# A change to a kernel

A Trainium2 kernel in raw Bass. Each change is traced through the code before it is run; then its result is given, and at the end why.

## The inputs

From the reference program:

~~~python
kernel_name = 'mk_macaron_d1_jaxref_r4_1d1b89'
~~~

The reference program's inputs, by name, type and shape:

~~~text
L0_attn_x: float32 [4, 1024, 256]
L0_attn_Wq: float32 [256, 256]
L0_attn_Wk: float32 [256, 256]
L0_attn_Wv: float32 [256, 256]
L0_attn_Wa: float32 [256, 512]
L0_attn_Wg: float32 [256, 256]
L0_attn_Wo: float32 [256, 256]
L0_attn_ln1_scale: float32 [256]
L0_attn_ln1_bias: float32 [256]
L0_attn_W1: float32 [256, 1024]
L0_attn_b1: float32 [1024]
L0_attn_W2: float32 [1024, 256]
L0_attn_b2: float32 [256]
L0_attn_ln2_scale: float32 [256]
L0_attn_ln2_bias: float32 [256]
L0_ffn_gate_w: float32 [256, 8]
L0_ffn_gate_b: float32 [8]
L0_ffn_w1: float32 [8, 256, 1024]
L0_ffn_b1: float32 [8, 1024]
L0_ffn_w2: float32 [8, 1024, 256]
L0_ffn_b2: float32 [8, 256]
~~~

## The kernel

This version passes the check below. Parts that the changes do not touch are left out, as marked.

~~~python
from contextlib import ExitStack
import concourse.bass as bass
from concourse import mybir
F32 = mybir.dt.float32
F32R = mybir.dt.float32r
BF16 = mybir.dt.bfloat16
I32 = mybir.dt.int32
ALU = mybir.AluOpType
ACT = mybir.ActivationFunctionType
AX = mybir.AxisListType.X
P = 128
BATCH, SEQ, D, F = 4, 1024, 256, 1024
N = BATCH * SEQ
NE, CAP = 8, 160
SLOTS = NE * CAP
KD, KF = D // P, F // P
NT = N // P
BT = 512
# ... lines 19 to 24 stand in the diff
GE = 4
NG = NE // GE
GT = GE * CAP // P
GS = GE * CAP
QT = 2
QW = QT * P
RE, IM, KK, VV, GG, QQ = range(6)
NPR = 6
WE = KD * F + KF * D
# ... lines 34 to 40 left out
STEPS = (
    (2, "load_z", 0), (-1, "wo", 0), (0, "read", 4), (-2, "down", 1), (-2, "gelu", 7), (-1, "load_quarter", 0),
# ... lines 43 to 71 left out
class Chain:
    def __init__(self, eng, sem):
        self.eng, self.sem, self.base, self.n = eng, sem, 0, 0
    def step(self, ins):
        ins.then_inc(self.sem, 1)
        self.n += 1
        return self.n
    def after(self, n=None):
        n = self.n if n is None else n
        self.eng.wait_ge(self.sem, self.base + n)
    def link(self, ins):
        self.step(ins)
        self.after()
# ... lines 85 to 89 left out
        self.turn = i + c // 2
# ... lines 91 to 104 left out
def norm_rows(nc, out, x, mean, rstd):
    return nc.vector.tensor_scalar(out, x, mean, rstd, ALU.subtract, ALU.mult)
def macaron_kernel(nc, x, wq, wk, wv, wa, wg, wo, ln1_s, ln1_b, w1, b1, w2, b2, ln2_s, ln2_b,
                   gate_w, gate_b, ew1, eb1, ew2, eb2, out):
    x_mid = nc.dram_tensor("x_mid", [N, D], F32, kind="Internal").ap()
    z_mid = nc.dram_tensor("z_mid", [N, D], F32, kind="Internal").ap()
    xf = x.rearrange("b s d -> (b s) d")
    outf = out.rearrange("b s d -> (b s) d")
    ctx = ExitStack()
    with ctx:
# ... lines 115 to 121 stand in the diff
            desc=sb("desc", [P, NE], F32),
            first_slot=sb("first_slot", [P, NE], F32),
            tile_no=sb("tile_no", [P, ST], F32),
            tok_t=sb("tok_t", [P, NT], F32),
            tok_p=sb("tok_p", [P, 1], F32),
            not_first=sb("not_first", [P, NE, NT], F32),
            gate_w=sb("gate_w_sb", [P, KD, NE], F32), gate_b=sb("gate_b_sb", [P, NE], F32),
            eb=sb("eb", [NE * KF, P], F32), eb2r=sb("eb2r", [NE * KD, P], F32),
            b1t=sb("b1t", [P, NE * KF], F32), b2t=sb("b2t", [P, NE * KD], F32),
            eps_in=sb("eps_in", [P, ST], F32), eps_ln=sb("eps_ln", [P, ST], F32),
# ... lines 132 to 137 stand in the diff
        w1_h, w1_l = sb("w1_h", [P, KD, F], F32R), sb("w1_l", [P, KD, F], F32R)
        w2_h, w2_l = sb("w2_h", [P, KF, D], F32R), sb("w2_l", [P, KF, D], F32R)
        ring0 = sb("ring0", [P, WE], F32)
        dense = dict(w_in_h=w_in_h, w_in_l=w_in_l, wo_f=wo_f, w1_h=w1_h, w1_l=w1_l,
# ... lines 142 to 153 stand in the diff
        sems = ctx.enter_context(Semaphores(nc))
        def sb(name, shape, dt):
            return ctx.enter_context(nc.sbuf_tensor(f"{name}_{turn}", shape, dt))
        def sem(name):
            return sems.new(f"{name}_{turn}")
        ring = [ring0] + [sb(f"ring{s}", [P, WE], F32) for s in range(1, GE)]
        xg = sb("xg", [P, ST, D], F32)
        xn = sb("xn", [P, 2, D], F32)
        xdt = sb("xdt", [P, KD, SLOTS], F32)
        hid = sb("hid", [P, 2, KF, CAP], F32)
        eot = sb("eot", [P, KD, GS], F32)
        xo = sb("xo", [P, GT, D], F32)
# ... lines 166 to 184 left out
        if first:
            xc = [sb(f"xc{k}", [P, JT, D], F32) for k in range(RB)]
            xs = [xg[:, k * JT:(k + 1) * JT, :] for k in range(2)]
            xso = hot[:].rearrange("p t n -> p (t n)").bitcast(F32)[:, 0:GT * D].rearrange("p (t d) -> p t d", d=D)
            sto, mvo = sb("sto", [P, ST, 6], F32), sb("mvo", [P, ST, 2], F32)
            rso = sb("rso", [P, ST], F32)
            xt = [hid[:, k].rearrange("p m n -> p (m n)")[:, 0:KD * BT].rearrange("p (k n) -> p k n", k=KD)
                  for k in range(2)]
        made = sem("made")
# ... lines 194 to 199 stand in the diff
        w_in = [sem(f"w_in{k}") for k in range(GE)]
        raw_in = [sem(f"raw_in{k}") for k in range(RB)]
        raw_hi = sem("raw_hi")
        raw_done = sem("raw_done")
# ... lines 204 to 247 left out
        def raw_pieces():
            hi, lo = dense["w_in_h"], dense["w_in_l"]
            wa, wk, wv, wg, wq, wo, w1, w2 = dense_src
            for half in range(2):
                c = slice(half * D, (half + 1) * D)
                yield wa[:, c].rearrange("(k p) n -> p k n", p=P), hi[:, :, c], lo[:, :, c]
            for at, w in ((KK, wk), (VV, wv), (GG, wg), (QQ, wq)):
                c = slice(at * D, (at + 1) * D)
                yield w.rearrange("(k p) n -> p k n", p=P), hi[:, :, c], lo[:, :, c]
            for part in range(2):
                c = slice(part * F // 2, (part + 1) * F // 2)
                yield w1[:, c].rearrange("(k p) n -> p k n", p=P), dense["w1_h"][:, :, c], dense["w1_l"][:, :, c]
            for part in range(2):
                c = slice(part * KF // 2, (part + 1) * KF // 2)
                yield (w2[part * F // 2:(part + 1) * F // 2, :].rearrange("(k p) n -> p k n", p=P),
                       dense["w2_h"][:, c, :], dense["w2_l"][:, c, :])
        pieces = list(raw_pieces()) if first else []
        def raw_view(n):
            shape = pieces[n][1].shape
            return xc[n % RB][:].rearrange("p a b -> p (a b)")[:, 0:shape[1] * shape[2]].rearrange(
                "p (k n) -> p k n", k=shape[1])
        @block.sync
        def _(sp):
            if first:
                sp.dma_start(cst["gate_w"][:], gate_w.rearrange("(k p) e -> p k e", p=P)).then_inc(gp_in, 16)
# ... lines 273 to 278 stand in the diff
                        sp.wait_ge(tp_ready, KD * (n - RB + 1))
# ... lines 280 to 285 stand in the diff
                    sp.wait_ge(down_ready, KD * (e - GE + 1))
                sp.dma_start(w1_of(s), ew1[e].rearrange("(k p) f -> p k f", p=P)).then_inc(w_in[s], 16)
                sp.dma_start(w2_of(s), ew2[e].rearrange("(m p) d -> p m d", p=P)).then_inc(w_in[s], 16)
                if first and e == GE - 1:
                    sp.wait_ge(tp_ready, NB * KD)
                    for k in range(RB):
                        sp.wait_ge(z_kept[k], 16 * (NB // RB))
                    wo = dense_src[5]
                    sp.dma_start(dense["wo_f"][:], wo.rearrange("(k p) n -> p k n", p=P)).then_inc(wo_in, 16)
# ... lines 295 to 300 stand in the diff
            own = Chain(pool, gps)
            if first:
                def put(t, pattern, base=0, rows=0):
                    own.step(nc.gpsimd.iota(t, pattern=pattern, base=base, channel_multiplier=rows,
                                            allow_small_or_imprecise_dtypes=True))
                own.step(nc.gpsimd.memset(cst["ident"][:], 0.0))
# ... lines 307 to 318 left out
                own.after()
                own.step(nc.gpsimd.affine_select(out=cst["ident"][:], in_=cst["ident"][:], compare_op=ALU.not_equal,
# ... lines 321 to 327 left out
                for n in range(NB):
                    js = slice(n % 2 * JT, (n % 2 + 1) * JT)
                    pool.wait_ge(x_in[n % RB], 16 * (n // RB) + 16)
                    if n >= 2:
                        pool.wait_ge(xs_kept[n % 2], 16 * (n // 2))
                    nc.gpsimd.tensor_tensor(xs[n % 2], xc[n % RB][:],
                                            cst["ln2b"][:].unsqueeze(1).to_broadcast([P, JT, D]),
                                            ALU.add).then_inc(xs_ready, 1)
# ... lines 336 to 361 left out
            if first:
                for k in range(RB):
                    pool.wait_ge(z_kept[k], 16 * (NB // RB))
            for a in range(ST):
                if first:
                    pool.wait_ge(ovar, a + 1)
                    own.link(nc.gpsimd.tensor_tensor(rso[:, a:a + 1], mvo[:, a, 1:2], cst["eps_in"][:, 0:1], ALU.add))
# ... lines 369 to 371 left out
                    scatter(a, dst, xso, scattered)
                    pool.wait_ge(xo_ready, a + 1)
                    scatter(a, z_rows, xo, z_scattered)
                else:
                    pool.wait_ge(xo_ready, a + 1)
                    scatter(a, dst, xo, scattered)
            for k in range(GT):
                pool.wait_ge(scattered[k], 16 * NG)
                if first:
                    pool.wait_ge(z_scattered[k], 16 * NG)
        @block.vector
        def _(v):
            own = Chain(v, dve)
# ... lines 385 to 391 stand in the diff
                def row_stats(n):
                    js = range(n % 2 * JT, (n % 2 + 1) * JT)
                    v.wait_ge(x_in[n % RB], 16 * (n // RB) + 16)
                    if n >= 2:
                        v.wait_ge(xn_ready, n - 1)
                    for t, j in enumerate(js):
                        own.step(V.bn_stats(st[:, j, :], xc[n % RB][:, t, :]))
                    own.after()
# ... lines 400 to 404 left out
                def row_norm(n):
# ... lines 406 to 408 left out
                    for t in range(JT):
                        j = n % 2 * JT + t
                        ins = norm_rows(nc, xc[n % RB][:, t, :], xc[n % RB][:, t, :], mv[:, j, 0:1], rs[:, j:j + 1])
                    ins.then_inc(xn_ready, 1)
                def row_logits(n):
# ... lines 414 to 416 left out
                    V.tensor_tensor(cst["logits"][:, n * JT:(n + 1) * JT, :], lg, gb, ALU.add).then_inc(lg_done, 1)
# ... lines 418 to 432 left out
            V.tensor_tensor(r8[0], lg, wide(top), ALU.subtract).then_inc(shifted, 1)
# ... lines 434 to 478 left out
            own.step(V.scalar_tensor_tensor(ids[0][:], ids[0][:], float(P), ids[2][:], ALU.subtract, ALU.add))
            V.tensor_copy(idx_g[:], ids[1][:]).then_inc(idx_ready, 1)
            own.link(V.tensor_tensor(gate[:], lst[:, 2, :], lst[:, 3, :], ALU.add))
            own.step(V.tensor_copy(idx_s[:], ids[0][:]))
            own.link(V.tensor_tensor(gate[:], gate[:], lst[:, 4, :], ALU.add))
            own.link(V.tensor_scalar(gate[:], gate[:], 0.5, None, ALU.mult))
            for n, tiles in enumerate(BATCHES):
# ... lines 486 to 488 left out
                own.after()
# ... lines 490 to 496 left out
                for a in tiles:
                    if a >= XB:
                        v.wait_ge(gtp_ready, a - XB + 1)
                    norm_rows(nc, xn[:, a % XB, :], xg[:, a, :], mv[:, a, 0:1],
# ... lines 501 to 511 stand in the diff
                if a >= GT:
                    v.wait_ge((z_scattered if first else scattered)[k], 16)
                if not first:
                    V.scalar_tensor_tensor(xo[:, k, :], bank[6 + a % 2][:, 0:D], gate[:, a:a + 1], xg[:, a, :],
                                           ALU.mult, ALU.add).then_inc(xo_ready, 1)
                    continue
                V.scalar_tensor_tensor(xo[:, k, :], bank[6 + a % 2][:, 0:D], gate[:, a:a + 1], xg[:, a, :],
                                       ALU.mult, ALU.add).then_inc(xo_made, 1)
# ... lines 520 to 524 left out
                V.tensor_tensor(xso[:, k, :], xo[:, k, :], cst["ln2b"][:], ALU.add).then_inc(xso_ready, 1)
# ... lines 526 to 529 left out
        def _(act):
            S = nc.scalar
            if first:
                for n in range(NB):
                    rows = slice(n * BT, (n + 1) * BT)
                    act.wait_ge(xs_ready, n + 1)
                    act.dma_start(dst[rows, :].rearrange("(j p) d -> p j d", p=P), xs[n % 2]).then_inc(xs_kept[n % 2], 16)
                    act.wait_ge(xn_ready, n + 1)
                    act.dma_start(z_rows[rows, :].rearrange("(j p) d -> p j d", p=P),
                                  xc[n % RB][:]).then_inc(z_kept[n % RB], 16)
                    for d in range(KD):
                        act.wait_ge(tp_ready, KD * n + d + 1)
                        S.activation(xt[n % 2][:, d, :], bank[4 * (n % 2) + d][:], ACT.Copy).then_inc(xt_ready, 1)
            act.wait_ge(shifted, 1)
            S.activation(r8[2], r8[0], ACT.Exp).then_inc(exped, 1)
            def turn_in(a):
                act.wait_ge(gtp_ready, a + 1)
                S.activation(xdt[:, :, a * P:(a + 1) * P],
                             bank[6 + a % 2][:, 0:KD * P].rearrange("p (k n) -> p k n", k=KD),
                             ACT.Copy).then_inc(xdt_ready, 1)
            def up(e):
                for m in range(KF):
                    b = m % 4
                    act.wait_ge(up_ready[b], 2 * e + m // 4 + 1)
                    S.activation(hid[:, e % 2, m, :], bank[b][:, 0:CAP], ACT.Gelu_apprx_tanh,
                                 bias=cst["b1t"][:, e * KF + m:e * KF + m + 1]).then_inc(gelu_done[b], 1)
            def down(e):
                if e >= GE:
                    act.wait_ge(otp_ready, -(-(e - GE + 1) * CAP // P))
                for d in range(KD):
                    act.wait_ge(down_ready, e * KD + d + 1)
                    S.activation(eot[:, d, slots(e)], bank[4 + d][:, 0:CAP], ACT.Identity,
                                 bias=cst["b2t"][:, e * KD + d:e * KD + d + 1]).then_inc(eo_done, 1)
# ... lines 563 to 567 left out
        def _(pe):
            T = nc.tensor
            ident = cst["ident"]
            if first:
# ... lines 572 to 574 left out
                T.transpose(bank[4][:, NE * KF:NE * (KF + KD)], cst["eb2r"][:],
                            ident[0:NE * KD, 0:NE * KD]).then_inc(bt_ready, 1)
# ... lines 577 to 603 left out
            T.matmul(bank[3][:, NT * NE:2 * NT * NE], cst["ones"][:], m2, start=True, stop=True).then_inc(count_ready, 1)
# ... lines 605 to 617 left out
            def up(e):
# ... lines 619 to 623 left out
                for m in range(KF):
# ... lines 625 to 627 left out
                    for k in range(KD):
                        ins = T.matmul(bank[b][:, 0:CAP], w1_of(s)[:, k, m * P:(m + 1) * P],
                                       xdt[:, k, e * CAP:(e + 1) * CAP], start=k == 0, stop=k == KD - 1)
                    ins.then_inc(up_ready[b], 1)
            def down(e):
# ... lines 633 to 636 left out
                for d in range(KD):
                    for m in range(KF):
                        ins = T.matmul(bank[4 + d][:, 0:CAP], w2_of(e % GE)[:, m, d * P:(d + 1) * P],
                                       hid[:, e % 2, m, :], start=m == 0, stop=m == KF - 1)
                    ins.then_inc(down_ready, 1)
            def turn_out(a):
                pe.wait_ge(eo_done, KD * (-(-(a + 1) * P // CAP)))
                if a > 1:
                    pe.wait_ge(xo_made if first else xo_ready, a - 1)
                else:
                    pe.wait_ge(xdt_ready, ST)
                c = slice(a % GT * P, (a % GT + 1) * P)
# ... lines 649 to 657 stand in the diff
        def sb(name, shape, dt=F32):
            return ctx.enter_context(nc.sbuf_tensor(name, shape, dt))
        def sem(name):
# ... lines 661 to 667 stand in the diff
        kv = [sb(f"kv{k}", [P, KD, BT]) for k in range(2)]
        qg = [sb(f"qg{k}", [P, KD, BT]) for k in range(2)]
        ta, tb, tg, tc, td = (sb(f"t_{k}", [P, KD, BT]) for k in "abgcd")
        carry = sb("carry", [P, KD, 3])
# ... lines 672 to 678 stand in the diff
        ht_h, ht_l = sb("ht_h", [P, KF, QW], F32R), sb("ht_l", [P, KF, QW], F32R)
# ... lines 680 to 686 stand in the diff
        tiny, quarter, minus_one = sb("tiny", [P, 1]), sb("quarter", [P, 1]), sb("minus_one", [P, JT])
        spare, spare_v = sb("spare", [P, 3]), sb("spare_w", [P, 1])
        stq = [sb(f"stq{k}", [P, QT, 6]) for k in range(3)]
        shq = [sb(f"shq{k}", [P, QT]) for k in range(2)]
        mvq = [sb(f"mvq{k}", [P, QT, 2]) for k in range(3)]
        rsq = [sb(f"rsq{k}", [P, QT]) for k in range(3)]
        proj = bank[0:2]
        upb = bank[2:4]
        turn_n, turn_x, o_attn, o_ffn = bank[4:8]
        par_in, par_ready, ring_in = sem("par_in"), sem("par_ready"), sem("ring_in")
        dve, actc, gps = sem("dve_own"), sem("act_own"), sem("gps_own")
        z_in = [sem(f"z_in{k}") for k in range(3)]
        xr_in = [sem(f"xr_in{k}") for k in range(2)]
        o_stored = sem("o_stored")
        zh_ready = sem("zh_ready")
        proj_ready = [sem(f"proj_ready{k}") for k in range(2)]
# ... lines 703 to 711 left out
        n_ready, nt_ready, yf_ready, yt_ready = sem("n_ready"), sem("nt_ready"), sem("yf_ready"), sem("yt_ready")
# ... lines 713 to 717 left out
        def wait(eng, s, value):
            if not isinstance(value, int) or value > 0:
                eng.wait_ge(s, value)
        def is_first(b):
            return isinstance(b.i, int) and b.c == 0
        def steps(b, n):
            for k, name, j in STEPS:
                if n is None or 0 <= n + k < NB:
                    yield name, b.plus(k), j
        def run(eng, do, own, per):
            def go(b, n):
                for name, at, j in steps(b, n):
                    if name in do:
                        do[name](at, j)
# ... lines 732 to 738 left out
        def _(sp):
            def load_z(b, j):
                rows = z_mid[b.n * BT:(b.n + 1) * BT, :].rearrange("(j p) d -> p j d", p=P)
                if b.n >= 3:
# ... lines 743 to 757 stand in the diff
                wait(sp, x_ready, 2 * b.n - 1 + q)
                sp.dma_start(xr[q][:], xrows).then_inc(xr_in[q], 16)
            run(sp, dict(load_z=load_z, load_quarter=load_quarter), Chain(sp, gps), 0)
            sp.dma_start(ring0[:, 0:KD * F].rearrange("p (k f) -> p k f", k=KD),
                         ew1[0].rearrange("(k p) f -> p k f", p=P)).then_inc(ring_in, 16)
            sp.dma_start(ring0[:, KD * F:WE].rearrange("p (m d) -> p m d", m=KF),
                         ew2[0].rearrange("(m p) d -> p m d", p=P)).then_inc(ring_in, 16)
            sp.wait_ge(ring_in, 32)
        @block.gpsimd
        def _(pool):
# ... lines 768 to 775 left out
            own.after()
            G.memset(rsq[0][:], 0.0).then_inc(par_ready, 1)
            def power(rs, mv, eps, n, done, shift=None):
                own.step(G.tensor_tensor(rs[:], mv[:, :, 1], cst[eps][:, 0:n], ALU.add))
# ... lines 780 to 803 left out
        def _(v):
# ... lines 805 to 807 left out
            def stats(src, st, mv, n, done):
                for t in range(n):
                    own.step(V.bn_stats(st[:, t, :], src(t)))
                own.after()
                V.memset(spare_v[:], 0.0)
                for t in range(n):
                    ins = V.bn_aggr(mv[:, t, :], st[:, t, :])
                    if t < n - 1:
                        own.step(ins)
# ... lines 817 to 823 stand in the diff
                                             ALU.subtract))
                for k in range(KD):
                    v.wait_ge(zh_ready, b.n * KD + (k + 1))
                    V.tensor_tensor(zt_l[:, k, :], proj[k][:], zt_h[:, k, :].bitcast(F32),
                                    ALU.subtract).then_inc(proj_read[k], 1)
            def fold(b, j):
# ... lines 830 to 832 left out
                at = 1 + 3 * h
                if i == 1:
                    v.wait_ge(proj_read[0], use + (at + 2))
                    v.wait_ge(proj_ready[1], use + (at + 2))
                    V.tensor_tensor(k, k, proj[1][:], ALU.mult).then_inc(proj_read[1], 1)
                if i == 2:
                    v.wait_ge(proj_read[0], use + (at + 3))
                    v.wait_ge(proj_ready[1], use + (at + 3))
                    V.tensor_tensor(g, g, proj[1][:], ALU.mult).then_inc(proj_read[1], 1)
            def bits(t):
                return t.bitcast(I32)
            def size(b, j):
                for h in range(KD):
                    v.wait_ge(squares, b.n * 2 + (h + 1))
                    V.tensor_tensor(ta[:, h, :], ta[:, h, :], tb[:, h, :], ALU.add).then_inc(m2_ready, 1)
# ... lines 848 to 850 left out
            def denominator(b, j):
                own.after()
                for h in range(KD):
                    v.wait_ge(rho, b.n * 2 + (h + 1))
                    V.tensor_tensor(tc[:, h, :], tc[:, h, :], ta[:, h, :], ALU.add).then_inc(den_done, 1)
            def tangent(b, h):
                v.wait_ge(inverted, b.n * 2 + (h + 1))
                own.step(V.tensor_tensor(td[:, h, :], tc[:, h, :], tb[:, h, :], ALU.mult))
                V.tensor_tensor(tb[:, h, :], im[:, h, :], tb[:, h, :], ALU.mult).then_inc(im_used, 1)
                v.wait_ge(im_used, b.n * 2 + (h + 1))
                V.scalar_tensor_tensor(tb[:, h, :], td[:, h, :], 2.0, tb[:, h, :], ALU.subtract,
                                       ALU.mult).then_inc(t_done, 1)
            def phase(b, j):
                for h in range(KD):
                    first = 0.0 if b.par == 0 else carry[:, h, 0:1]
                    v.wait_ge(angle, b.n * 2 + (h + 1))
                    V.tensor_tensor_scan(td[:, h, :], tb[:, h, :], tb[:, h, :], first, ALU.add,
                                         ALU.add).then_inc(phi, 1)
            def whole(b, j):
                for h in range(KD):
                    v.wait_ge(rounded, b.n * 2 + (h + 1))
                    V.scalar_tensor_tensor(tb[:, h, :], td[:, h, :], TURN, bits(tc[:, h, :]), ALU.mult,
                                           ALU.subtract).then_inc(frac, 1)
# ... lines 874 to 887 left out
            def scan(b, part):
                k = kv[b.par]
                out, src = (k, ta) if part == 0 else (ta, tb)
                own.after()
                for h in hs:
                    first = 0.0 if b.par == 0 else carry[:, h, 1 + part:2 + part]
                    own.step(V.tensor_tensor_scan(out[:, h, :], tg[:, h, :], src[:, h, :], first, ALU.mult, ALU.add))
            def rotate(b, j):
                k = kv[b.par]
                own.after()
                if b.par == 0:
                    own.step(V.tensor_copy(carry[:, :, 1:2], k[:, :, BT - 1:BT]))
                    own.step(V.tensor_copy(carry[:, :, 2:3], ta[:, :, BT - 1:BT]))
                    own.after()
                own.step(V.tensor_tensor(k[:], k[:], td[:], ALU.mult))
                own.step(V.tensor_tensor(ta[:], ta[:], tc[:], ALU.mult))
            def gated(b, part):
                k, g = kv[b.par], qg[b.par]
                if part == 0:
                    own.after()
                    V.tensor_tensor(k[:], k[:], ta[:], ALU.add).then_inc(rotated, 1)
                    v.wait_ge(rotated, b.n + 1)
                    wait(v, wo_ready, b.n * 2)
                    V.tensor_tensor(yo[:], k[:], g[:], ALU.mult).then_inc(yg_done, 2)
            def mix_stats(b, q):
                quarter_no = b.n * 2 + q
                v.wait_ge(wo_ready, quarter_no + 1)
                v.wait_ge(z_in[b.n % 3], b.n // 3 * 16 + 16)
                wait(v, nt_ready, quarter_no)
                V.tensor_tensor(vn[:], o_attn[:].rearrange("p (t d) -> p t d", t=QT), zb[b.n % 3][:, q * QT:(q + 1) * QT, :],
                                ALU.add).then_inc(o_attn_read, 1)
                v.wait_ge(o_attn_read, quarter_no + 1)
                wait(v, rstd[0], quarter_no)
                stats(lambda t: vn[:, t, :], stq[0], mvq[0], QT, var[0])
            def mix_split(b, q):
# ... lines 923 to 929 stand in the diff
                pair = slice(2 * m, 2 * m + 2)
                V.tensor_tensor(ht_l[:, pair, :], hf[m % 2][:], ht_h[:, pair, :].bitcast(F32),
                                ALU.subtract).then_inc(h_split, 1)
            def out_stats(b, q):
                quarter_no = b.n * 2 + q
                o = o_ffn[:].rearrange("p (t d) -> p t d", t=QT)
                v.wait_ge(down_ready, quarter_no + 1)
                stats(lambda t: o[:, t, :], stq[1], mvq[1], QT, var[1])
                v.wait_ge(var[1], quarter_no + 1)
                wait(v, o_stored, quarter_no * 16)
                wait(v, x3_ready, quarter_no)
                for t in range(QT):
                    ins = V.scalar_tensor_tensor(xo[:, t, :], o[:, t, :], mvq[1][:, t, 0:1], ln2s_b[:],
                                                 ALU.subtract, ALU.mult)
# ... lines 944 to 946 left out
            def out_norm(b, q):
                quarter_no = b.n * 2 + q
                v.wait_ge(o_ffn_read, quarter_no + 1)
                v.wait_ge(rstd[1], quarter_no + 1)
# ... lines 951 to 957 left out
                v.wait_ge(x_ready, quarter_no + 1)
                wait(v, rstd[2], quarter_no)
                stats(lambda t: xo[:, t, :], stq[2], mvq[2], QT, var[2])
            def logits(b, q):
                v.wait_ge(lgq_ready, b.n * 2 + (q + 1))
                V.tensor_tensor(cst["logits"][:, bass.ds(b.n * JT + q * QT, QT), :],
                                turn_x[:, 0:QT * NE].rearrange("p (t e) -> p t e", e=NE),
                                cst["gate_b"][:].unsqueeze(1).to_broadcast([P, QT, NE]), ALU.add).then_inc(lgq_done, 1)
# ... lines 966 to 973 left out
        def _(act):
            S = nc.scalar
            own = Chain(act, actc)
            act.wait_ge(par_ready, 1)
            def norm_rows_act(out, x, rs, shift, n, done):
                for t in range(n):
                    ins = S.activation(out[:, t, :], x[:, t, :], ACT.Identity, scale=rs[:, t:t + 1],
                                       bias=shift[:, t:t + 1])
# ... lines 982 to 987 left out
            def next_norm(b, q):
                act.wait_ge(rstd[2], b.n * 2 + (q + 1))
                wait(act, x3t_ready, b.n * 2 + q)
                norm_rows_act(x3, xo, rsq[2], shq[1], QT, x3_ready)
            def z_turn(b, j):
                for k in range(KD):
                    act.wait_ge(proj_ready[k], b.n * 7 + 1)
                    S.activation(zt_h[:, k, :], proj[k][:], ACT.Copy).then_inc(zh_ready, 1)
            def read(b, j):
# ... lines 997 to 999 left out
                at = b.n * 7 + (1 + 3 * h + i + 1)
                act.wait_ge(proj_ready[0], at)
                if i == 0:
                    if later:
                        wait(act, gate_done, b.n)
                    S.activation(re[:, h, :], proj[0][:], ACT.Copy).then_inc(proj_read[0], 1)
                    act.wait_ge(proj_ready[1], at)
                    if later:
                        wait(act, im_used, b.n * 2 + (h - 1))
                    S.activation(im[:, h, :], proj[1][:], ACT.Copy).then_inc(proj_read[1], 1)
                if i == 1:
                    if b.c > 1 or not isinstance(b.i, int):
                        wait(act, yg_done, b.n * 2 + (h - 3))
                    S.activation(k, proj[0][:], ACT.Copy).then_inc(proj_read[0], 1)
                if i == 2:
                    S.activation(g, proj[0][:], ACT.Silu).then_inc(proj_read[0], 1)
            def square(b, j):
                act.wait_ge(proj_read[0], b.n * 7 + 5)
                act.wait_ge(proj_read[1], b.n * 7 + 5)
                wait(act, rotated, b.n)
                for h in range(KD):
                    own.step(S.activation(ta[:, h, :], re[:, h, :], ACT.Square))
                    S.activation(tb[:, h, :], im[:, h, :], ACT.Square).then_inc(squares, 1)
            def root(b, j):
                for h in range(KD):
                    act.wait_ge(m2_ready, b.n * 2 + (h + 1))
                    S.activation(ta[:, h, :], ta[:, h, :], ACT.Sqrt, bias=tiny[:, 0:1]).then_inc(rho, 1)
            def inverse(b, j):
# ... lines 1028 to 1030 left out
                for h in range(KD):
                    own.after(own.n - 1 + h)
                    S.activation(tb[:, h, :], tb[:, h, :], ACT.Abs_reciprocal_sqrt).then_inc(inverted, 1)
            def gate_half(b, j):
                act.wait_ge(rho, b.n * 2 + KD)
                S.activation(tg[:], ta[:], ACT.Sigmoid).then_inc(half_ready, 1)
            def phase(b, j):
                for h in range(KD):
                    act.wait_ge(t_done, b.n * 2 + (h + 1))
                    S.activation(tb[:, h, :], tb[:, h, :], ACT.Arctan, scale=-1.0).then_inc(angle, 1)
                own.step(S.activation(spare[:, 0:1], tiny[:], ACT.Silu))
            def rounding(b, j):
                for h in range(KD):
                    act.wait_ge(phi, b.n * 2 + (h + 1))
                    S.activation(tc[:, h, :].bitcast(I32), td[:, h, :], ACT.Copy, scale=TURN).then_inc(rounded, 1)
            def whole(b, j):
                act.wait_ge(frac, b.n * 2 + KD)
                own.step(S.activation(td[:], tb[:], ACT.Abs))
                own.step(S.activation(tc[:], tb[:], ACT.Sin, scale=TWO_PI))
                own.after(own.n - 1)
                S.activation(td[:], td[:], ACT.Sin, scale=-TWO_PI, bias=quarter[:, 0:1]).then_inc(trig, 1)
            def back(b, j):
# ... lines 1053 to 1070 stand in the diff
                wait(act, h_split, b.n * 8 + (4 * q + (m - 1 if m > 1 else 0)))
                for t in range(2):
                    ins = S.activation(hf[m % 2][:, t, :], upb[m % 2][:, t * QW:(t + 1) * QW],
                                       ACT.Gelu_apprx_tanh, bias=b1_t[:, 2 * m + t:2 * m + t + 1])
                    own.step(ins)
                own.after()
                S.activation(ht_h[:, 2 * m:2 * m + 2, :], hf[m % 2][:], ACT.Copy).then_inc(gelu_done[m % 2], 1)
            def next_turn(b, q):
                quarter_no = b.n * 2 + q
                act.wait_ge(x3t_ready, quarter_no + 1)
                wait(act, lgq_ready, quarter_no)
                S.activation(x3t[:].rearrange("p k n -> p (k n)"), turn_x[:], ACT.Copy).then_inc(x3t_done, 1)
            run(act, dict(mix_norm=mix_norm, next_norm=next_norm, z_turn=z_turn, read=read, back=back, square=square, root=root, inverse=inverse, phase=phase, rounding=rounding, turns=whole,
                          gate_half=gate_half, mix_turn=mix_turn, gelu=gelu, next_turn=next_turn), own,
                2 * (13 + (JT - 1) + 2 * (3 + KF + 2 * (QT - 1))))
        @block.tensor
        def _(pe):
            T = nc.tensor
            pe.wait_ge(par_ready, 1)
            def split_matmul(out, left, right, start, stop):
                T.matmul(out, left[0], right[0], start=start, stop=False)
                T.matmul(out, left[0], right[1], start=False, stop=False)
                return T.matmul(out, left[1], right[0], start=False, stop=stop)
            def z_turn(b, j):
                pe.wait_ge(z_in[b.n % 3], b.n // 3 * 16 + 16)
                for k in range(KD):
                    wait(pe, proj_read[k], b.n * 7)
                    for t in range(JT):
                        ins = T.transpose(proj[k][:, t * P:(t + 1) * P], zb[b.n % 3][:, t, k * P:(k + 1) * P], ident[:])
                    ins.then_inc(proj_ready[k], 1)
            def project(b, j):
# ... lines 1102 to 1104 left out
                for n in range(2):
                    wait(pe, proj_read[n], b.n * 7 + (1 + 3 * h + i))
                    c = slice((2 * i + n) * D + h * P, (2 * i + n) * D + (h + 1) * P)
                    for k in range(KD):
                        ins = split_matmul(proj[n][:], (w_in_h[:, k, c], w_in_l[:, k, c]),
                                           (zt_h[:, k, :], zt_l[:, k, :]), k == 0, k == KD - 1)
                    ins.then_inc(proj_ready[n], 1)
            def wo(b, q):
                quarter_no = b.n * 2 + q
                pe.wait_ge(yg_done, b.n * 2 + 2)
                wait(pe, o_attn_read, quarter_no)
                for t in range(QT):
                    c = slice((q * QT + t) * P, (q * QT + t + 1) * P)
                    for k in range(KD):
                        ins = T.matmul(o_attn[:, t * D:(t + 1) * D], yo[:, k, c], wo_f[:, k, :], start=k == 0,
                                       stop=k == KD - 1)
                ins.then_inc(wo_ready, 1)
# ... lines 1122 to 1128 stand in the diff
                                          ident[:])
                ins.then_inc(nt_ready, 1)
            def up(b, j):
                q, m = divmod(j, KF // 2)
                if m == 0:
                    pe.wait_ge(yt_ready, b.n * 2 + (q + 1))
                wait(pe, gelu_done[m % 2], b.n * 4 + (2 * q + m // 2))
                for t in range(2):
                    c = slice((2 * m + t) * P, (2 * m + t + 1) * P)
                    for k in range(KD):
                        ins = split_matmul(upb[m % 2][:, t * QW:(t + 1) * QW], (w1_h[:, k, c], w1_l[:, k, c]),
                                           (yt_h[q][:, k, :], yt_l[:, k, :]), k == 0, k == KD - 1)
                ins.then_inc(up_ready[m % 2], 1)
            def down(b, q):
                quarter_no = b.n * 2 + q
                wait(pe, o_ffn_read, quarter_no)
                for t in range(QT):
                    c = slice(t * P, (t + 1) * P)
                    o = o_ffn[:, t * D:(t + 1) * D]
                    for m in range(KF):
                        if t == 0 and m % 2 == 0:
                            pe.wait_ge(h_split, b.n * 8 + (4 * q + m // 2 + 1))
                        split_matmul(o, (ht_h
[:, m, c], ht_l[:, m, c]), (w2_h[:, m, :], w2_l[:, m, :]), m == 0, False)
# ... lines 1153 to 1160 stand in the diff
                pe.wait_ge(x3_ready, quarter_no + 1)
                wait(pe, lgq_done, quarter_no)
                for k in range(KD):
                    for t in range(QT):
                        ins = T.transpose(turn_x[:, k * QW + t * P:k * QW + (t + 1) * P], x3[:, t, k * P:(k + 1) * P],
                                          ident[:])
                ins.then_inc(x3t_ready, 1)
            def logits(b, q):
                pe.wait_ge(x3t_done, b.n * 2 + (q + 1))
                for t in range(QT):
                    for k in range(KD):
                        ins = T.matmul(turn_x[:, t * NE:(t + 1) * NE], x3t[:, k, t * P:(t + 1) * P],
                                       cst["gate_w"][:, k, :], start=k == 0, stop=k == KD - 1)
                ins.then_inc(lgq_ready, 1)
            run(pe, dict(z_turn=z_turn, project=project, wo=wo, mix_turn=mix_turn, up=up, down=down,
# ... lines 1176 to 1194 left out
~~~

## The check

Each version is built for the chip and then run in the instruction-level simulator with its race detector on. The run must end, and the outputs must be finite and agree with the reference within bounds. A version can fail by a data race, a semaphore race, a deadlock, NaN or inf, wrong values, a read of memory that it has not written, or a refusal by the build. The simulator fills memory that was never written with NaN and refuses most reads of bytes that still belong to an earlier tile.

## Change 1, to the kernel above

~~~diff
--- before.py
+++ after.py
@@ -19,6 +19,7 @@
 JT = BT // P
 NB = N // BT
 XB = 2
+W1_PIECES = (6, 7)
 RB = 4
 ST = SLOTS // P
 BATCHES = (range(0, 2), range(2, 5), range(5, ST))
@@ -115,7 +116,7 @@
         def sb(name, shape, dt, c=ctx):
             return c.enter_context(nc.sbuf_tensor(name, shape, dt))
         cst = dict(
-            ident=sb("ident", [P, P], F32), ident_r=sb("ident_r", [P, P], F32R),
+            ident=sb("ident", [P, P], F32),
             iota_p=sb("iota_p", [P, P], F32),
             before=sb("before", [P, P], F32),
             ones=sb("ones", [P, P], F32),
@@ -132,6 +133,7 @@
             minus_half=sb("minus_half", [P, ST], F32),
             logits=sb("logits", [P, NT, NE], F32),
             ln2b=sb("ln2b", [P, D], F32),
+            ln1s=sb("ln1s", [P, KD], F32), ln1b=sb("ln1b", [P, KD], F32), b1=sb("b1_t", [P, KF], F32),
         )
         w_in_h, w_in_l = sb("w_in_h", [P, KD, NPR * D], F32R), sb("w_in_l", [P, KD, NPR * D], F32R)
         wo_f = sb("wo_f", [P, KD, D], F32)
@@ -142,12 +144,12 @@
                      w2_h=w2_h, w2_l=w2_l)
         dense_src = (wa, wk, wv, wg, wq, wo, w1, w2)
         bank = [ctx.enter_context(nc.psum_tensor(f"bank{k}", [P, 512], F32)) for k in range(8)]
-        expert_half_step(nc, 0, xf, x_mid, z_mid, ln2_b, bank, cst, ring0, gate_w, gate_b, ew1, eb1, ew2, eb2, dense,
-                         dense_src)
+        expert_half_step(nc, 0, xf, x_mid, z_mid, (ln2_b, ln1_s, ln1_b, b1), bank, cst, ring0, gate_w, gate_b, ew1, eb1,
+                         ew2, eb2, dense, dense_src)
         attention(nc, x_mid, z_mid, outf, bank, cst, dense, ring0, ew1, ew2, b1, b2, ln1_s, ln1_b, ln2_s, ln2_b)
         expert_half_step(nc, 1, outf, outf, None, None, bank, cst, ring0, gate_w, gate_b, ew1, eb1, ew2, eb2, None,
                          None)
-def expert_half_step(nc, turn, src, dst, z_rows, shift_row, bank, cst, ring0, gate_w, gate_b, ew1, eb1, ew2, eb2,
+def expert_half_step(nc, turn, src, dst, z_rows, norms, bank, cst, ring0, gate_w, gate_b, ew1, eb1, ew2, eb2,
                      dense, dense_src):
     first = turn == 0
     with ExitStack() as ctx:
@@ -194,6 +196,7 @@
         gp_in = sem("gp_in")
         x_in = [sem(f"x_in{k}") for k in range(RB)]
         z_kept, xs_kept = [sem(f"z_kept{k}") for k in range(RB)], [sem(f"xs_kept{k}") for k in range(2)]
+        ln1_in, b1_ready, b1_done = sem("ln1_in"), sem("b1_ready"), sem("b1_done")
         xo_made, row_in, wo_in = sem("xo_made"), sem("row_in"), sem("wo_in")
         xs_ready, ovar, orstd, xso_ready = sem("xs_ready"), sem("ovar"), sem("orstd"), sem("xso_ready")
         z_scattered = [sem(f"z_scattered{k}") for k in range(GT)]
@@ -273,6 +276,7 @@
                 sp.dma_start(cst["gate_b"][:], gate_b.partition_broadcast(P)).then_inc(gp_in, 16)
                 sp.dma_start(cst["eb"][:], eb1.rearrange("e (m p) -> (e m) p", p=P)).then_inc(gp_in, 16)
                 sp.dma_start(cst["eb2r"][:], eb2.rearrange("e (m p) -> (e m) p", p=P)).then_inc(gp_in, 16)
+                shift_row, ln1_s, ln1_b, b1 = norms
                 sp.dma_start(cst["ln2b"][:], shift_row.partition_broadcast(P)).then_inc(row_in, 16)
                 for n in range(NB):
                     if n >= RB:
@@ -280,6 +284,10 @@
                         sp.wait_ge(z_kept[n % RB], 16 * (n // RB))
                     sp.dma_start(xc[n % RB][:], src[n * BT:(n + 1) * BT, :].rearrange("(j p) d -> p j d", p=P)).then_inc(
                         x_in[n % RB], 16)
+            if first:
+                for name, w in (("ln1s", ln1_s), ("ln1b", ln1_b), ("b1", b1)):
+                    sp.dma_start(cst[name][:], w.rearrange("(k p) -> p k", p=P),
+                                 allow_slow_non_contiguous=True).then_inc(ln1_in, 16)
             for e in range(0 if first else 1, NE):
                 s = e % GE
                 if e >= GE:
@@ -295,6 +303,8 @@
                     for n, (piece, _, _) in enumerate(pieces):
                         if n >= RB:
                             sp.wait_ge(raw_done, n + 1 - RB)
+                        if W1_PIECES[0] <= n - RB <= W1_PIECES[1]:
+                            sp.wait_ge(b1_ready, n - RB - W1_PIECES[0] + 1)
                         sp.dma_start(raw_view(n), piece).then_inc(raw_in[n % RB], 16)
         @block.gpsimd
         def _(pool):
@@ -385,7 +395,6 @@
             V = nc.vector
             if first:
                 v.wait_ge(made, 1)
-                own.link(V.tensor_copy(cst["ident_r"][:], cst["ident"][:]))
                 v.wait_ge(bt_ready, 1)
                 own.step(V.tensor_copy(cst["b1t"][:], bank[4][:, 0:NE * KF]))
                 V.tensor_copy(cst["b2t"][:], bank[4][:, NE * KF:NE * (KF + KD)]).then_inc(bt_done, 1)
@@ -501,11 +510,28 @@
                               rs[:, a:a + 1]).then_inc(gxn_ready, 1)
             if first:
                 v.wait_ge(wo_in, 16)
+            if first:
+                v.wait_ge(ln1_in, 48)
             for n, (_, hi, lo) in enumerate(pieces):
                 v.wait_ge(raw_in[n % RB], 16 * (n // RB + 1))
+                if n in W1_PIECES:
+                    raw = raw_view(n)
+                    for k in range(KD):
+                        ins = V.tensor_scalar(hi[:, k, :], raw[:, k, :], cst["ln1s"][:, k:k + 1], None, ALU.mult)
+                    ins.then_inc(raw_hi, 1)
+                    v.wait_ge(raw_hi, n + 1)
+                    for k in range(KD):
+                        ins = V.scalar_tensor_tensor(lo[:, k, :], raw[:, k, :], cst["ln1s"][:, k:k + 1],
+                                                     hi[:, k, :].bitcast(F32), ALU.mult, ALU.subtract)
+                    ins.then_inc(raw_done, 1)
+                    continue
                 V.tensor_copy(hi, raw_view(n)).then_inc(raw_hi, 1)
                 v.wait_ge(raw_hi, n + 1)
                 V.tensor_tensor(lo, raw_view(n), hi.bitcast(F32), ALU.subtract).then_inc(raw_done, 1)
+            if first:
+                v.wait_ge(b1_ready, 2)
+                V.tensor_tensor(cst["b1"][:], cst["b1"][:], bank[5][:, 256:256 + KF], ALU.add).then_inc(b1_done, 1)
+                v.wait_ge(b1_done, 1)
             for a in range(ST):
                 k = a % GT
                 v.wait_ge(otp_ready, a + 1)
@@ -649,9 +675,22 @@
                 for d in range(KD):
                     ins = T.transpose(bank[6 + a % 2][:, d * P:(d + 1) * P], eot[:, d, c], ident[:])
                 ins.then_inc(otp_ready, 1)
+            def hidden_bias():
+                pe.wait_ge(ln1_in, 48)
+                for i, n in enumerate(W1_PIECES):
+                    pe.wait_ge(raw_in[n % RB], 16 * (n // RB + 1))
+                    raw = raw_view(n)
+                    for m in range(KF // 2):
+                        at = 256 + i * KF // 2 + m
+                        for k in range(KD):
+                            ins = T.matmul(bank[5][:, at:at + 1], raw[:, k, m * P:(m + 1) * P],
+                                           cst["ln1b"][:, k:k + 1], start=k == 0, stop=k == KD - 1)
+                    ins.then_inc(b1_ready, 1)
             do = dict(turn_in=turn_in, up=up, down=down, turn_out=turn_out)
             for name, n in expert_steps():
                 do[name](n)
+                if first and (name, n) == ("down", 2):
+                    hidden_bias()
 def attention(nc, x_mid, z_mid, outf, bank, cst, dense, ring0, ew1, ew2, b1, b2, ln1_s, ln1_b, ln2_s, ln2_b):
     with ExitStack() as ctx:
         sems = ctx.enter_context(Semaphores(nc))
@@ -661,7 +700,7 @@
             return sems.new(name)
         w_in_h, w_in_l, wo_f = (dense[k] for k in ("w_in_h", "w_in_l", "wo_f"))
         w1_h, w1_l, w2_h, w2_l = (dense[k] for k in ("w1_h", "w1_l", "w2_h", "w2_l"))
-        ident, ident_r = cst["ident"], cst["ident_r"]
+        ident = cst["ident"]
         zb = [sb(f"zb{k}", [P, JT, D]) for k in range(3)]
         zt_h, zt_l = sb("zt_h", [P, KD, BT], F32R), sb("zt_l", [P, KD, BT], F32R)
         re, im = sb("re", [P, KD, BT]), sb("im", [P, KD, BT])
@@ -672,7 +711,6 @@
         yo = sb("yo", [P, KD, BT])
         xr = [sb(f"xr{k}", [P, QT, D]) for k in range(2)]
         vn = sb("vn", [P, QT, D])
-        yf = sb("yf", [P, KD, QW])
         yt_h = [sb(f"yt_h{k}", [P, KD, QW], F32R) for k in range(2)]
         yt_l = sb("yt_l", [P, KD, QW], F32R)
         hf = [sb(f"hf{k}", [P, 2, QW]) for k in range(2)]
@@ -680,7 +718,10 @@
         xo = sb("xq", [P, QT, D])
         x3 = sb("x3", [P, QT, D])
         x3t = sb("x3t", [P, KD, QW])
-        ln1s_t, ln1b_t, b1_t = sb("ln1s_t", [P, KD]), sb("ln1b_t", [P, KD]), sb("b1_tt", [P, KF])
+        b1_t = cst["b1"]
+        scale_f, scale_h = sb("scale_f", [P, KD, P]), sb("scale_h", [P, KD, P], F32R)
+        scale_l = sb("scale_l", [P, KD, P], F32R)
+        ln1b_raw = sb("ln1b_raw", [64, D])
         ln2s_b = sb("ln2s_b", [P, D])
         b2_raw, b2_hl = sb("b2_raw", [64, D]), sb("b2_hl", [P, D], F32R)
         b2_up, ones_r = sb("b2_up", [64, D], F32R), sb("ones_r", [P, P], F32R)
@@ -743,15 +784,11 @@
                     sp.wait_ge(o_attn_read, 2 * (b.n - 2))
                 sp.dma_start(zb[b.n % 3][:], rows).then_inc(z_in[b.n % 3], 16)
                 if is_first(b):
-                    sp.dma_start(ln1s_t[:], ln1_s.rearrange("(k p) -> p k", p=P),
-                                 allow_slow_non_contiguous=True).then_inc(par_in, 16)
-                    sp.dma_start(ln1b_t[:], ln1_b.rearrange("(k p) -> p k", p=P),
-                                 allow_slow_non_contiguous=True).then_inc(par_in, 16)
-                    sp.dma_start(b1_t[:], b1.rearrange("(k p) -> p k", p=P),
-                                 allow_slow_non_contiguous=True).then_inc(par_in, 16)
                     sp.dma_start(ln2s_b[:], ln2_s.partition_broadcast(P)).then_inc(par_in, 16)
                     sp.dma_start(b2_raw[0:1, :], b2.partition_broadcast(1)).then_inc(par_in, 16)
                     sp.dma_start(b2_raw[32:33, :], b2.partition_broadcast(1)).then_inc(par_in, 16)
+                    sp.dma_start(ln1b_raw[0:1, :], ln1_b.partition_broadcast(1)).then_inc(par_in, 16)
+                    sp.dma_start(ln1b_raw[32:33, :], ln1_b.partition_broadcast(1)).then_inc(par_in, 16)
             def load_quarter(b, q):
                 r = bass.ds(b.n * BT + q * QW, QW)
                 xrows = x_mid[r, :].rearrange("(j p) d -> p j d", p=P)
@@ -817,7 +854,14 @@
                 ins.then_inc(done, 1)
             def z_low(b, j):
                 if is_first(b):
-                    v.wait_ge(par_in, 16 * 6)
+                    v.wait_ge(par_in, 16 * 5)
+                    own.step(V.tensor_tensor(b2_raw[0:1, :], b2_raw[0:1, :], ln1b_raw[0:1, :], ALU.add))
+                    own.link(V.tensor_tensor(b2_raw[32:33, :], b2_raw[32:33, :], ln1b_raw[32:33, :], ALU.add))
+                    for k in range(KD):
+                        own.step(V.tensor_scalar(scale_f[:, k, :], ident[:], cst["ln1s"][:, k:k + 1], None, ALU.mult))
+                    own.after()
+                    own.link(V.tensor_copy(scale_h[:], scale_f[:]))
+                    own.step(V.tensor_tensor(scale_l[:], scale_f[:], scale_h[:].bitcast(F32), ALU.subtract))
                     own.step(V.tensor_copy(b2_hl[0:1, :], b2_raw[0:1, :]))
                     own.link(V.tensor_copy(b2_up[32:33, :], b2_raw[32:33, :]))
                     own.link(V.tensor_tensor(b2_hl[32:33, :], b2_raw[32:33, :], b2_up[32:33, :].bitcast(F32),
@@ -923,7 +967,8 @@
                 quarter_no = b.n * 2 + q
                 v.wait_ge(yf_ready, quarter_no + 1)
                 wait(v, down_ready, quarter_no)
-                V.tensor_tensor(yt_l[:], yf[:], yt_h[q][:].bitcast(F32), ALU.subtract).then_inc(yt_ready, 1)
+                V.tensor_tensor(yt_l[:], turn_n[:].rearrange("p (k n) -> p k n", k=KD), yt_h[q][:].bitcast(F32),
+                                ALU.subtract).then_inc(yt_ready, 1)
             def split(b, j):
                 q, m = divmod(j, KF // 2)
                 v.wait_ge(gelu_done[m % 2], b.n * 4 + (2 * q + m // 2 + 1))
@@ -1053,18 +1098,9 @@
                 own.step(S.activation(spare[:, 1:2], tiny[:], ACT.Gelu_apprx_tanh))
             def mix_turn(b, q):
                 quarter_no = b.n * 2 + q
-                if is_first(b):
-                    act.wait_ge(par_in, 16 * 6)
                 act.wait_ge(nt_ready, quarter_no + 1)
-                wait(act, yt_ready, quarter_no)
                 wait(act, down_ready, quarter_no - 1)
-                for out in (yf, yt_h[q]):
-                    for k in range(KD):
-                        ins = S.activation(out[:, k, :], turn_n[:, k * QW:(k + 1) * QW], ACT.Identity,
-                                           scale=ln1s_t[:, k:k + 1], bias=ln1b_t[:, k:k + 1])
-                        if out is yf or k < KD - 1:
-                            own.step(ins)
-                ins.then_inc(yf_ready, 1)
+                S.activation(yt_h[q][:].rearrange("p k n -> p (k n)"), turn_n[:], ACT.Copy).then_inc(yf_ready, 1)
             def gelu(b, j):
                 q, m = divmod(j, KF // 2)
                 act.wait_ge(up_ready[m % 2], b.n * 4 + (2 * q + m // 2 + 1))
@@ -1122,7 +1158,7 @@
             def mix_turn(b, q):
                 quarter_no = b.n * 2 + q
                 pe.wait_ge(n_ready, quarter_no + 1)
-                wait(pe, yf_ready, quarter_no)
+                wait(pe, yt_ready, quarter_no)
                 for k in range(KD):
                     for t in range(QT):
                         ins = T.transpose(turn_n[:, k * QW + t * P:k * QW + (t + 1) * P], vn[:, t, k * P:(k + 1) * P],
@@ -1153,8 +1189,9 @@
                     T.matmul(o, ones_r[:], b2_hl[:], start=False, stop=False)
                     for k in range(KD):
                         part = o[:, k * P:(k + 1) * P]
-                        T.matmul(part, yt_h[q][:, k, c], ident_r[:], start=False, stop=False)
-                        ins = T.matmul(part, yt_l[:, k, c], ident_r[:], start=False, stop=k == KD - 1)
+                        T.matmul(part, yt_h[q][:, k, c], scale_h[:, k, :], start=False, stop=False)
+                        T.matmul(part, yt_h[q][:, k, c], scale_l[:, k, :], start=False, stop=False)
+                        ins = T.matmul(part, yt_l[:, k, c], scale_h[:, k, :], start=False, stop=k == KD - 1)
                 ins.then_inc(down_ready, 1)
             def next_turn(b, q):
                 quarter_no = b.n * 2 + q
~~~

### Trace

1. Hunks in order.
- H1: `W1_PIECES = (6, 7)`.
- H2, H10, H14: `ident_r` and its copy removed.
- H3: `cst` gains `ln1s`, `ln1b` [P, 2] and `b1` [P, 8].
- H4: `norms` tuple replaces `shift_row`.
- H5: semaphores `ln1_in`, `b1_ready`, `b1_done`.
- H6, H7: SP unpacks `norms`; three DMAs on `ln1_in`.
- H8: the SP piece loop waits `b1_ready` before reusing an `xc` slot.
- H11: DVE scales pieces 6, 7 by `ln1s`, then adds `bank[5][:, 256:264]` into `cst["b1"]`.
- H12: PE `hidden_bias` writes `bank[5]` columns 256..263 after `("down", 2)`.
- H15, H16: `yf` removed; `scale_f/h/l`, `ln1b_raw` added.
- H17, H18: `par_in` goes from 6 DMAs to 5; `z_low` gains DVE work and `own` steps.
- H19: `mix_split` reads `turn_n` (PSUM).
- H20: ACT `mix_turn` becomes one Copy; its `own.step` calls and two waits go.
- H21: PE `mix_turn` waits `yt_ready`.
- H22: PE `down` uses `scale_h`, `scale_l`.

2. Pieces. `raw_pieces` yields wa (0, 1), wk, wv, wg, wq (2..5), w1 (6, 7), w2 (8, 9). So 6 and 7 are w1, in `xc[2]` and `xc[3]`. Each is loaded as the second use of its slot: `raw_in[2] >= 16 * (6 // 4 + 1) = 32`. The guard holds for n = 10, 11 only, and n ends at 9, so the new SP wait never fires. It is also unneeded, as no later piece reuses slots 2 or 3. `raw_hi` and `raw_done` still rise by one per piece. `ln1_in` reaches 3 × 16 = 48, and both waiters ask for the full 48.

3. Can `hidden_bias` deadlock? PE waits there for pieces 6, 7. SP issues the pieces at `e == GE - 1` = 3, before any `down_ready` wait (those begin at e = 4). Piece 6 needs `raw_done >= 3`, piece 7 needs `raw_done >= 4`. DVE gives these in the piece loop, which follows the `BATCHES` loop. That loop waits `gtp_ready >= a - XB + 1`, at most 8 for a = 9, which is PE `turn_in(7)`. If `expert_steps()` put `turn_in(7)` after `("down", 2)`, PE and DVE would wait on each other. The order is left out (in lines 204 to 247). `turn_out` for a ≤ 1 waits `xdt_ready >= ST`, so all `turn_in` precede the first `turn_out`; whether they precede `("down", 2)` is not shown. No cycle follows from printed lines.

4. Bank 5 in `expert_half_step`. The existing users in `down(e)`:
- PE `down(e)`: `T.matmul(bank[4 + d][:, 0:CAP], ...)`, so d = 1 writes `bank[5][:, 0:160]`, then `then_inc(down_ready, 1)`.
- ACT `down(e)`: `act.wait_ge(down_ready, e * KD + d + 1)`, then it reads `bank[4 + d][:, 0:CAP]` and raises `eo_done`.

For e = 2, d = 1 the matmul raises `down_ready` to 6, and ACT then reads bank 5 on all 128 partitions and raises `eo_done` to 6.

5. Is the new PE write ordered with that read? `hidden_bias()` is called directly after PE `down(2)`. Its waits are `ln1_in >= 48`, `raw_in[2] >= 32` and `raw_in[3] >= 32`. None is on `eo_done`. Does a wait carry the order indirectly? `raw_in[2] >= 32` follows `raw_done >= 3` on SP, which follows DVE's `BATCHES` loop and `gtp_ready >= 8`. Those PE increments must precede `hidden_bias` for the run to end, so they can at best carry what PE waited on before `down(2)`. They cannot carry `eo_done >= 6`, because ACT can raise that only after PE's last instruction before `hidden_bias`. DVE's printed waits there on `wo_in` and `ln1_in` follow `tp_ready` and `z_kept`, which are earlier still. So the matmuls into `bank[5][:, 256:264]` (M = 128, all four quadrants) are unordered against ACT's read of `bank[5][:, 0:160]`. The columns are disjoint, but the Trainium skill, "PSUM — Partial Sum Buffer", states that two engines on one bank and quadrant collide whether or not they touch the same bytes, and that guards go by bank and quadrant. This is a bank conflict on every schedule.

6. The DVE read of bank 5. `v.wait_ge(b1_ready, 2)` orders it after the eight groups of `hidden_bias`. PE then goes on to `down(3)`, which writes `bank[5][:, 0:160]`. Its waits (lines 633 to 636) are unchanged, and `b1_done` is waited on by DVE alone. DVE reads only after pieces 8, 9, and before its `for a in range(ST)` loop. PE `turn_out(2)` waits `xo_made >= 1`, so only work after that is held back. `turn_out(2)` needs `eo_done >= 2 * ceil(384 / 160) = 6`, so it stands after `down(2)`; whether `down(3)` precedes it is not shown. ACT's read for e = 2, d = 1 is in any case unordered with the DVE read: `b1_ready` does not include `eo_done >= 6`. The same page counts a ScalarE read against a VectorE read as a collision. This is a second unordered pair on bank 5.

7. Written-bits. Each column `at` = 256..263 is a group with `start=k == 0` and two matmuls in a row, and no other group is open in bank 5 on PE. A later `start` clears bits and keeps data, so columns 256..263 stay readable. The values are sound.

8. Algebra. y = n·s + b. The up product is n·(s·w1) + (b·w1 + b1), which H11 and H12 form from raw w1: `raw[:, k, m*P:(m+1)*P]` has 512 columns for m = 0..3, and column `i * 4 + m` matches `b1_t[:, 2*m + t]`. The residual is n·diag(s) + b, formed by `scale_h/l` and by adding `ln1b_raw` rows 0 and 32 into `b2_raw`. Those rows are written by the two new DMAs, and `par_in` counts 5 × 16 = 80. Both inputs of each add start in the same quadrant.

9. `turn_n`. ACT reads it after `nt_ready`, DVE after `yf_ready`, and PE rewrites it after `yt_ready >= quarter_no`. The removed `wait(act, yt_ready, quarter_no)` is now carried through PE to `nt_ready`. DVE has one PSUM input and an SBUF output, which is legal. The removed `par_in` wait guarded `ln1s_t` and `b1_t`, which now come from the first phase.

10. Chain counts. ACT `mix_turn` loses 3 `own.step` calls per quarter (2 for `yf`, 1 for `yt_h`). The count passed to `run`, `2 * (13 + (JT - 1) + 2 * (3 + KF + 2 * (QT - 1)))`, is unchanged and still holds a `3` per quarter, beside `KF` for `gelu` and `2 * (QT - 1)` for the norms. `Chain.after` waits on `self.base + n`, and `is_first` tests `isinstance(b.i, int)`, so `run` may use a dynamic loop with `base` derived from `per`. If so, `per` = 84 against 72 real steps would make a later trip wait for a value never reached, or an assertion could stop the build. Any use of `per` is in lines 732 to 738, left out, and it is not certain that the printed tail belongs to the new version untouched in effect. The verdict cannot rest on it. DVE gains 6 steps in the first block only, with its count also left out.

11. Weighing. The bank-5 conflict of steps 5 and 6 follows from printed lines, holds on every schedule, and lies in the first `expert_half_step`, before `attention`. The stale count of step 10 would hang only later, unless the build checks it, and the cycle of step 3 depends on unseen order. The forecast is a data race on `bank[5]` between `hidden_bias` and ACT's `down(2)` read.

Verdict before the run: it fails with a data race (chance of passing: 6 in 100).

### Result

The version failed with a data race.

~~~text
PsumBankConflict: PSUM bank conflict (core 0): Activation READ(bank5) and the earlier PE WRITE(bank5) both use PSUM bank 5, partitions 0-31, and nothing orders them: the earlier instruction is PE instruction #308 and engine Activation is only synchronized with PE instructions through #298.
Prior Instruction I-1501 :  PE Matmult out=[dt.float32@bank5_set+260:[[512, 128], [1, 1]]] in=[dt.float32@ln1b_set+1:[[2, 128], [1, 1]], dt.float32@xc3_0_set+512:[[1024, 128], [1, 128]]] start_tensor_calc=False stop_tensor_calc=True tile_size=(128, 128) tile_position=(0, 0) 
Current Instruction I-997 : ACT Activation wait:S[down_ready_0]>=6 out=[dt.float32@eot_0_set+960:[[1280, 128], [1, 160]]] in=[dt.float32@bank5_set:[[512, 128], [1, 160]], dt.float32@b2t_set+5:[[16, 128], [1, 1]], 1, 0] func=ActivationFunctionType.Identity  update:S[eo_done_0]++1
~~~

## Trying a fix

Step 5 found it: PE Matmult I-1501, into bank5 column 260, is unordered with Activation I-997, the e = 2, d = 1 read of bank5 after `down_ready` 6. PE needs `eo_done` at 6. Step 6's DVE read needs PE held before `down(3)` by `b1_done`.

~~~diff
--- before.py
+++ after.py
@@ -678,4 +678,5 @@
             def hidden_bias():
                 pe.wait_ge(ln1_in, 48)
+                pe.wait_ge(eo_done, KD * 3)
                 for i, n in enumerate(W1_PIECES):
                     pe.wait_ge(raw_in[n % RB], 16 * (n // RB + 1))
@@ -687,4 +688,5 @@
                                            cst["ln1b"][:, k:k + 1], start=k == 0, stop=k == KD - 1)
                     ins.then_inc(b1_ready, 1)
+                pe.wait_ge(b1_done, 1)
             do = dict(turn_in=turn_in, up=up, down=down, turn_out=turn_out)
             for name, n in expert_steps():
~~~

`eo_done` at 6 puts ACT's last read for expert 2 before the bias matmuls and, through `b1_ready`, before DVE's read. `b1_done` puts that read before any later PE write. DVE reaches it through pieces 8 and 9, which need only `raw_done` and loads, so no new cycle appears. Risks are the unseen step order and the unchanged ACT count of step 10, which the printed steps do not seem to match exactly even before the change. Chance of passing: 82 in 100.

The patched version passed the check.

The pass confirms that the pair in the message is ordered and that both waits are met; it was not run on a chip. The patch cures the fault and keeps the change. It gives up overlap: PE issues nothing further until DVE has split pieces 8 and 9 and added the bias. That `down(3)` lacked such a guard rests on left-out lines, and the `b1_done` wait was not tested alone. A wait directly before `down(3)` would hold PE less only if other steps stand between, which the left-out step order does not show; DVE's add before piece 8 would let PE go on without waiting for pieces 8 and 9. The forecast's doubt about the ACT count also rests on left-out lines.

## Why change 1 failed

The rule comes from the Trainium skill, "PSUM — Partial Sum Buffer": two engines that access one bank and quadrant at the same time collide, even at disjoint columns. On a chip an overlap in time would raise `PSUM_COLLISION` and can corrupt the read (not run). Before the change PE next wrote bank 5 in `down(3)`, whose waits are left out, and no printed DVE line read bank 5 in that stretch.

The trace in hindsight. Step 5 decided it. Step 1 misnumbers the hunks: "H12: PE `hidden_bias`" is hunk 11, and "H22" is hunk 20, the last; step 8's "H11 and H12" are hunks 10 and 11.

Step 3 rested on the left-out `expert_steps()` order; the failing run reached piece 7's matmuls and the patched version ran to the end, so no cycle lies there. Step 10 rested on a guessed use of `per` in left-out lines, and its 72 assumes that 84 counted the old steps exactly. The patched version leaves the count at 84 and passed, so the count neither stopped the build nor hung the run. Whether `down(3)` could have met DVE's read without the `b1_done` wait was not run.

To carry over. When a change borrows spare columns of a PSUM bank that another engine reads or writes, list every access to the same bank and quadrants by any engine. Check that each new access is ordered, directly or through a chain of waits, against every listed access of a different engine, since disjoint columns in the same bank and quadrant give no protection.
